# A change to a kernel

A Trainium2 kernel in raw Bass. Each change is traced through the code before it is run; then its result is given, and at the end why.

## The inputs

From the reference program:

~~~python
kernel_name = 'mk_adaln_ffn_d1_seqx_r4_7a4c13'
~~~

The reference program's inputs, by name, type and shape:

~~~text
x: float32 [32, 256, 256]
fside_BxSxS_0: float32 [32, 256, 256]
itok_B_0_5: int32 [32]
L0_cond_braak_embed: float32 [6, 256]
L0_ffn_norm_w: float32 [256]
L0_ffn_w1: float32 [1024, 256]
L0_ffn_w3: float32 [1024, 256]
L0_ffn_w2: float32 [256, 1024]
L0_ffn_gate_w: float32 [8, 256]
L0_ffn_a1: float32 [8, 16, 256]
L0_ffn_b1: float32 [8, 1024, 16]
L0_ffn_a3: float32 [8, 16, 256]
L0_ffn_b3: float32 [8, 1024, 16]
L0_ffn_a2: float32 [8, 16, 1024]
L0_ffn_b2: float32 [8, 256, 16]
~~~

## The kernel

This version passes the check below. Parts that the changes do not touch are left out, as marked.

~~~python
from contextlib import ExitStack
import concourse.bass as bass
from concourse import mybir
from concourse.alu_op_type import AluOpType as ALU
F32 = mybir.dt.float32
F32R = mybir.dt.float32r
BF16 = mybir.dt.bfloat16
I32 = mybir.dt.int32
ACT = mybir.ActivationFunctionType
AXIS = mybir.AxisListType
P = 128
BATCH, S, D = 32, 256, 256
F, E, R = 1024, 8, 16
STAGES = 6
ER = E * R
SC = S // P
DC = D // P
FC = F // P
TILE = 512
KT = TILE // P
TILES = BATCH * S // TILE
COLS = BATCH * SC
SCALING = 32.0 / 16.0
EPS = 1e-06
RING = 4
GROUP = 4
GCOLS = GROUP * SC
RSQRT_SEED = float(0x5F3759DF)
def adaln_moe_ffn(nc, x, side, itok, embed, norm_w, w1, w3, w2, gate_w, a1, b1, a3, b3, a2, b2, out):
    ctx = ExitStack()
    with ctx:
        def sem(name):
            return ctx.enter_context(nc.semaphore(name))
        def sems(name, n):
            return [sem(f"{name}{k}") for k in range(n)]
        def sb(stack, name, shape, dt=F32):
            return stack.enter_context(nc.sbuf_tensor(name, shape, dt))
        bank = [ctx.enter_context(nc.psum_tensor(f"bank{k}", [P, 512], F32)) for k in range(8)]
        t_scratch = nc.dram_tensor("t_scratch", [BATCH * P, DC * S], F32, kind="Internal").ap()
        hot_scratch = nc.dram_tensor("hot_scratch", [2, E, COLS, P], BF16, kind="Internal").ap()
        scale_scratch = nc.dram_tensor("scale_scratch", [2, COLS, P], F32, kind="Internal").ap()
# ... lines 42 to 45 left out
        def split(name, shape, stack=ctx):
            return sb(stack, name + "_hi", shape, F32R), sb(stack, name + "_lo", shape, F32R)
# ... lines 48 to 134 left out
        y_scaled = sb(late, "y_scaled", [P, KT // 2, D])
# ... lines 136 to 143 left out
        b_ordered = sem("b_ordered")
        wT_ready = sem("wT_ready")
        w_hi_ready = sem("w_hi_ready")
        w_lo_ready = sem("w_lo_ready")
        bias_ready = sem("bias_ready")
        bias_copied = sem("bias_copied")
        seq_loaded = sems("seq_loaded", RING)
        q_ready = sem("q_ready")
        qkT_ready = sem("qkT_ready")
        qT_hi_ready = sem("qT_hi_ready")
        kT_hi_ready = sem("kT_hi_ready")
        qkT_lo_ready = sem("qkT_lo_ready")
        scores_ready = sem("scores_ready")
        max_ready = sem("max_ready")
        prob_ready = sem("prob_ready")
        value_hi_ready = sem("value_hi_ready")
        value_lo_ready = sem("value_lo_ready")
        probT_ready = sem("probT_ready")
        probT_hi_ready = sem("probT_hi_ready")
        probT_lo_ready = sem("probT_lo_ready")
        o_ready = sem("o_ready")
        oT_copied = sem("oT_copied")
        oT_squared = sem("oT_squared")
        sq_summed = sem("sq_summed")
        gate_ready = sem("gate_ready")
        eps_ready = sem("eps_ready")
        gate_read = sem("gate_read")
        t_stored = sems("t_stored", 2)
        route_chain = sem("route_chain")
        gap_ready = sem("gap_ready")
        rho_ready = sem("rho_ready")
        scales_ready = sem("scales_ready")
        rows_ready = sem("rows_ready")
        rows_copied = sem("rows_copied")
        rows_stored = sem("rows_stored")
        tile_loaded = sems("tile_loaded", 2)
        x_loaded = sems("x_loaded", 2)
        out_stored = sems("out_stored", 2)
        rt_ready = sem("rt_ready")
        t_scaled_ready = sem("t_scaled_ready")
        t_hi_ready = sem("t_hi_ready")
        t_lo_ready = sem("t_lo_ready")
        u_ready = sem("u_ready")
        v_ready = sem("v_ready")
        v_hi_ready = sem("v_hi_ready")
        v_lo_ready = sem("v_lo_ready")
        h1_first = sem("h1_first")
        h3_first = sem("h3_first")
        h1_second = sem("h1_second")
        h3_second = sem("h3_second")
        silu_a_ready = sem("silu_a_ready")
        silu_b_ready = sem("silu_b_ready")
        act_a_ready = sem("act_a_ready")
        act_b_ready = sem("act_b_ready")
        act_br_ready = sem("act_br_ready")
        act_s_ready = sem("act_s_ready")
        s_hi_ready = sem("s_hi_ready")
        br_hi_ready = sem("br_hi_ready")
        down_in_ready = sem("down_in_ready")
        down_done = sem("down_done")
        z_in_ready = sem("z_in_ready")
        z_a_ready = sem("z_a_ready")
        z_b_ready = sem("z_b_ready")
        z_ready = sem("z_ready")
        z_hi_ready = sem("z_hi_ready")
        z_lo_ready = sem("z_lo_ready")
        y_ready = sem("y_ready")
        y0_copied = sem("y0_copied")
        y1_copied = sem("y1_copied")
        yT_ready = sem("yT_ready")
        y_scaled_ready = sem("y_scaled_ready")
        out_a_ready = sem("out_a_ready")
        out_b_ready = sem("out_b_ready")
        block = ctx.enter_context(nc.Block())
        def f32(ap):
            return ap.bitcast(F32)
        jobs = []
        def nw_at(c):
            return nw[:, c:c + 1]
        a13_in = (a1_in, a3_in)
        jobs.append(([(128 * (2 * c + w), 128, a13_in[w][:, c * P:(c + 1) * P], ER)
                      for c in range(DC) for w in range(2)],
                     [(256 * c, 256, a13T[0][:, c].rearrange("p w e -> p (w e)"),
                       a13T[1][:, c].rearrange("p w e -> p (w e)"), nw_at(c)) for c in range(DC)]))
        for src, dst in ((w1_in, w1T), (w3_in, w3T)):
            for c in range(DC):
                for j0 in range(0, FC, 4):
                    jobs.append(([(128 * k, 128, src[:, j0 + k, c * P:(c + 1) * P], P) for k in range(4)],
                                 [(0, 512, dst[0][:, c, j0 * P:(j0 + 4) * P],
                                   dst[1][:, c, j0 * P:(j0 + 4) * P], nw_at(c))]))
        for src, dst in ((b1_by_j, b1T), (b3_by_j, b3T)):
            for j0 in range(0, FC, 4):
                jobs.append(([(128 * k, 128, src[:, j0 + k].rearrange("p e r -> p (e r)"), P) for k in range(4)],
                             [(0, 512, dst[0][:, j0 * P:(j0 + 4) * P],
                               dst[1][:, j0 * P:(j0 + 4) * P], SCALING)]))
        for j0 in range(0, FC, 2):
            jobs.append(([(128 * (2 * k + c), 128, w2_in[:, c, j0 + k:F:FC], P)
                          for k in range(2) for c in range(DC)],
                         [(0, 512, w2T[0][:, j0:j0 + 2].rearrange("p j d -> p (j d)"),
                           w2T[1][:, j0:j0 + 2].rearrange("p j d -> p (j d)"), 1.0)]))
        for j0 in range(0, FC, 4):
            jobs.append(([(128 * k, 128, a2_in[:, j0 + k:F:FC], ER) for k in range(4)],
                         [(0, 512, a2T[0][:, j0:j0 + 4].rearrange("p j e -> p (j e)"),
                           a2T[1][:, j0:j0 + 4].rearrange("p j e -> p (j e)"), 1.0)]))
        jobs.append(([(128 * c, 128, b2_in[:, c].rearrange("p e r -> p (e r)"), P) for c in range(DC)],
                     [(0, 256, b2T[0][:, :], b2T[1][:, :], SCALING)]))
        JOBS = len(jobs)
        JOB_STEPS = range(4, 8)
        JOBS_PER_STEP = JOBS // len(JOB_STEPS)
        W_LOADS, SMALL_LOADS = 10, 4
        TILE_LOADS = 16 * 5
        def job_no(i, k):
            return (i - JOB_STEPS[0]) * JOBS_PER_STEP + k
        qT_bank, kT_bank, score_bank, probT_bank, o_bank, gate_bank, row_bank, bias_bank = bank
        w_bank = bank[6:8]
        GATE_STRIDE = 16
        def seq(g, c):
            return 4 * g + c
        def group_of(g, c, lag):
            return g + (c - lag) // GROUP
        HEAD, TAIL = range(0, 8), range(28, 32)
        LOOP = range(8, 12)
        LOOPS = (TAIL[0] - LOOP[0]) // 4
        def tile_no(g, c):
            return 2 * g + c
        def chunk_no(g, c, j=0):
            return 2 * FC * g + FC * c + j
        h1_bank, h3_bank = (bank[0], bank[2]), (bank[1], bank[3])
        y_bank, sa_bank, ba_bank = (bank[4], bank[5]), bank[6], bank[7]
        @block.sync
        def _(sp):
            x_rows = x.rearrange("b (h p) d -> (b h) p d", p=P)
            side_rows = side.rearrange("b (h p) d -> (b h) p d", p=P)
            t_seqs = t_scratch.rearrange("(b p) n -> b p n", p=P)
            out_rows = out.rearrange("b (h p) d -> (b h) p d", p=P)
            def load(g, c, ring_full=True):
                slot, i = c % RING, seq(g, c)
                if ring_full:
                    sp.wait_ge(value_lo_ready, i - RING + 1)
                sp.dma_start(x_in[slot][:, :, :], x_rows[bass.ds(SC * i, SC)].rearrange("k p d -> p k d")
                             ).then_inc(seq_loaded[slot], 16)
                sp.dma_start(kv[slot][:, :, :], side_rows[bass.ds(SC * i, SC)].rearrange("k p d -> p k d")
                             ).then_inc(seq_loaded[slot], 16)
            def store(g, c):
                sp.wait_ge(oT_copied, seq(g, c) + 1)
                sp.dma_start(t_scratch[bass.ds(P * seq(g, c), P), :], oT[c % 2][:, :]
                             ).then_inc(t_stored[c % 2], 16)
            def store_rows(r):
                sp.wait_ge(rows_copied, r + 1)
                cols = bass.ds(GCOLS * r, GCOLS)
                sp.dma_start(hot_scratch[:, :, cols].rearrange("w e c n -> (w e) c n"), hot_rows[:, :]
                             ).then_inc(rows_stored, 16)
                sp.dma_start(scale_scratch[:, cols], scale_rows[:, :]).then_inc(rows_stored, 16)
            def step(g, c):
                if not isinstance(g, int) or c + 3 < BATCH:
                    load(g, c + 3)
                store(g, c - 1)
                if c % GROUP == 3 and c >= 11:
                    store_rows(group_of(g, c, 11))
            load(0, 0, ring_full=False)
            sp.dma_start(gate_in[:, :], gate_w).then_inc(small_loaded, 16)
            sp.dma_start(nw[:, :], norm_w.rearrange("(c p) -> p c", p=P),
                         allow_slow_non_contiguous=True).then_inc(small_loaded, 16)
            sp.dma_start(embed_in[:, :], embed).then_inc(small_loaded, 16)
            sp.dma_start(itok_in[:, :], itok.partition_broadcast(STAGES)).then_inc(small_loaded, 16)
            for c in range(1, RING):
                load(0, c, ring_full=False)
            for c in HEAD[1:]:
                step(0, c)
            with sp.Fori(0, LOOPS) as g:
                for c in LOOP:
                    step(g, c)
            def load_tile(g, c, buffers_used=True):
                par, cols = c % 2, bass.ds(KT * tile_no(g, c), KT)
                if buffers_used:
                    sp.wait_ge(z_lo_ready, tile_no(g, c) - 1)
                sp.dma_start(t_in[par][:, :, :, :].rearrange("p b c s -> p b (c s)"),
                             t_seqs[bass.ds(2 * tile_no(g, c), 2)].rearrange("b p n -> p b n")
                             ).then_inc(tile_loaded[par], 16)
                for w, dst in enumerate((mask1, mask_d)):
                    rows = hot_scratch[w, :, cols].rearrange("e k n -> e (k n)").unsqueeze(1)
                    sp.dma_start(dst[par][:, :], rows.to_broadcast([E, R, TILE])).then_inc(tile_loaded[par], 16)
                for w, dst in enumerate((rho, rstd)):
                    row = scale_scratch[w, cols].rearrange("k n -> (k n)")
                    sp.dma_start(dst[par][:, :], row.partition_broadcast(P)).then_inc(tile_loaded[par], 16)
            def load_x(g, c):
                sp.dma_start(x_out[c % 2][:, :, :],
                             x_rows[bass.ds(KT * tile_no(g, c), KT)].rearrange("k p d -> p k d")
                             ).then_inc(x_loaded[c % 2], 16)
            def store_out(g, c):
                half = KT // 2
                for ready, k in ((out_a_ready, 0), (out_b_ready, half)):
                    sp.wait_ge(ready, tile_no(g, c) + 1)
                    sp.dma_start(out_rows[bass.ds(KT * tile_no(g, c) + k, half)].rearrange("k p d -> p k d"),
                                 x_out[c % 2][:, k:k + half, :]).then_inc(out_stored[c % 2], 16)
            def stored(g, c):
                sp.wait_ge(out_stored[c % 2], 32 * (g + c // 2 + 1))
            sp.wait_ge(wT_ready, JOBS)
            for k in range(2):
                sp.wait_ge(t_stored[k], 32)
            sp.wait_ge(rows_stored, 32)
            load_tile(0, 0, buffers_used=False)
            load_tile(0, 1, buffers_used=False)
            for c in TAIL:
                step(0, c)
            store(0, BATCH - 1)
            for k in range(2):
                sp.wait_ge(t_stored[k], 16 * BATCH // 2)
            sp.wait_ge(gate_ready, BATCH)
            load_x(0, 0)
            load_x(0, 1)
            store_rows(6)
            store_rows(7)
            sp.wait_ge(rows_stored, 32 * BATCH // GROUP)
            with sp.Fori(0, 7) as g:
                for c in (1, 2):
                    load_tile(g, c + 1)
                    store_out(g, c - 1)
                    stored(g, c - 1)
                    load_x(g, c + 1)
            store_out(0, TILES - 2)
            store_out(0, TILES - 1)
            stored(0, TILES - 2)
            stored(0, TILES - 1)
        @block.gpsimd
        def _(pool):
            nc.gpsimd.memset(ident[:, :], 0.0).then_inc(const_ready, 1)
            pool.wait_ge(const_ready, 1)
            nc.gpsimd.affine_select(out=ident[:, :], in_=ident[:, :], compare_op=ALU.not_equal, fill=1.0,
                                    base=0, pattern=[[-1, P]], channel_multiplier=1).then_inc(const_ready, 1)
            nc.gpsimd.memset(ones[:, :], 1.0).then_inc(const_ready, 1)
            nc.gpsimd.iota(rank_key[:, :], pattern=[[-1, E]], base=E, channel_multiplier=0,
                           allow_small_or_imprecise_dtypes=True).then_inc(const_ready, 1)
            nc.gpsimd.iota(stage_id[:, :], pattern=[[0, 1]], base=0, channel_multiplier=1,
                           allow_small_or_imprecise_dtypes=True).then_inc(const_ready, 1)
            def value_low(g, c):
                pool.wait_ge(value_hi_ready, seq(g, c) + 1)
                hi, lo = value[c % 2]
                nc.gpsimd.tensor_tensor(lo[:, :, :], kv[c % RING][:, :, :], f32(hi[:, :, :]), ALU.subtract
                                        ).then_inc(value_lo_ready, 1)
            def sum_squares(g, c):
                pool.wait_ge(oT_squared, seq(g, c) + 1)
                nc.gpsimd.tensor_tensor(sq_sum[c % 2][:, :], oT_sq[c % 2][:, 0:S], oT_sq[c % 2][:, S:2 * S], ALU.add
                                        ).then_inc(sq_summed, 1)
            def step(g, c):
                value_low(g, c)
                if c >= 1:
                    sum_squares(g, c - 1)
            for c in HEAD:
                if c == JOB_STEPS[0]:
                    pool.wait_ge(w_loaded, 16 * W_LOADS)
# ... lines 395 to 399 left out
            with pool.Fori(0, LOOPS) as g:
                for c in LOOP:
                    step(g, c)
            for c in TAIL:
                step(0, c)
            def t_low(g, c):
                pool.wait_ge(t_hi_ready, tile_no(g, c) + 1)
                nc.gpsimd.tensor_tensor(t_lo[c % 2][:, :, :], t_scaled[:, :, :], f32(t_hi[c % 2][:, :, :]),
                                        ALU.subtract).then_inc(t_lo_ready, 1)
            def v_low(g, c, k):
                pool.wait_ge(v_hi_ready, 4 * tile_no(g, c) + k + 1)
                nc.gpsimd.tensor_tensor(v_lo[k][:, :], v_full[k][:, :], f32(v_hi[k][:, :]),
                                        ALU.subtract).then_inc(v_lo_ready, 1)
            def add_residual(g, c):
                half = x_out[c % 2][:, KT // 2:KT, :]
                pool.wait_ge(y_scaled_ready, tile_no(g, c) + 1)
                pool.wait_ge(x_loaded[c % 2], 16 * (g + c // 2 + 1))
                nc.gpsimd.tensor_tensor(half, y_scaled[:, :, :], half, ALU.add).then_inc(out_b_ready, 1)
            t_low(0, 0)
            v_low(0, 0, 0)
# ... lines 420 to 425 left out
                for c in (1, 2):
                    for k in range(4):
                        v_low(g, c, k)
                    add_residual(g, c - 1)
                    t_low(g, c + 1)
            for k in range(4):
                v_low(0, TILES - 1, k)
            add_residual(0, TILES - 2)
            add_residual(0, TILES - 1)
        @block.scalar
        def _(act):
            for dst, src in ((a1_in[:, :], a1.rearrange("e r d -> (e r) d")),
                             (a3_in[:, :], a3.rearrange("e r d -> (e r) d")),
                             (w1_in[:, :, :], w1.rearrange("(p j) d -> p j d", j=FC)),
                             (w3_in[:, :, :], w3.rearrange("(p j) d -> p j d", j=FC)),
                             (b1_in[:, :, :], b1.rearrange("e (p j) r -> p e (j r)", j=FC)),
                             (b3_in[:, :, :], b3.rearrange("e (p j) r -> p e (j r)", j=FC)),
                             (w2_in[:, :, :], w2.rearrange("(c p) f -> p c f", p=P)),
                             (a2_in[:, :], a2.rearrange("e r f -> (e r) f")),
                             (b2_in[:, 0], b2[:, 0:P, :].rearrange("e p r -> p e r")),
                             (b2_in[:, 1], b2[:, P:D, :].rearrange("e p r -> p e r"))):
                act.dma_start(dst, src).then_inc(w_loaded, 16)
            act.wait_ge(gate_wT_ready, 1)
            for c in range(DC):
                last = nc.scalar.activation(gateT[:, c, :], row_bank[:, c * E:(c + 1) * E], ACT.Copy,
                                            scale=nw_at(c))
            last.then_inc(gate_w_copied, 1)
            def weight_high(i, k):
                n = job_no(i, k)
                act.wait_ge(wT_ready, n + 1)
                for col, cols, hi, lo, scale in jobs[n][1]:
                    last = nc.scalar.activation(hi, w_bank[n % 2][:, col:col + cols], ACT.Copy, scale=scale)
                last.then_inc(w_hi_ready, 1)
            def qk_high(g, c):
                act.wait_ge(qkT_ready, seq(g, c) + 1)
                nc.scalar.activation(qT[c % 2][0][:, :], qT_bank[:, :], ACT.Copy).then_inc(qT_hi_ready, 1)
                nc.scalar.activation(kT[c % 2][0][:, :], kT_bank[:, :], ACT.Copy).then_inc(kT_hi_ready, 1)
            def value_high(g, c):
                act.wait_ge(seq_loaded[c % RING], 32 * (g + c // RING + 1))
                nc.scalar.activation(value[c % 2][0][:, :, :], kv[c % RING][:, :, :], ACT.Copy
                                     ).then_inc(value_hi_ready, 1)
            def exp(g, c):
                act.wait_ge(max_ready, seq(g, c) + 1)
                for h in range(SC):
                    last = nc.scalar.activation(prob[c % 2][:, h, :], score_bank[:, h * S:(h + 1) * S], ACT.Exp,
                                                bias=neg_max[c % 2][:, h:h + 1],
                                                accum_out=row_sum[c % RING][:, h:h + 1])
                last.then_inc(prob_ready, 1)
            def probT_high(g, c):
                act.wait_ge(probT_ready, seq(g, c) + 1)
                nc.scalar.activation(probT[c % 2][0][:, :], probT_bank[:, :], ACT.Copy).then_inc(probT_hi_ready, 1)
            def copy_oT(g, c):
                act.wait_ge(o_ready, seq(g, c) + 1)
                if c >= 2:
                    act.wait_ge(t_stored[c % 2], 16 * (2 * g + c // 2))
                nc.scalar.activation(oT[c % 2][:, :], o_bank[:, :], ACT.Copy).then_inc(oT_copied, 1)
                nc.scalar.activation(oT_sq[c % 2][:, :], o_bank[:, :], ACT.Square).then_inc(oT_squared, 1)
            def exp_gap(r):
                act.wait_ge(gap_ready, r + 1)
                nc.scalar.activation(scales[:, 0, :], g_t[:, :], ACT.Exp).then_inc(rho_ready, 1)
            def copy_rows(r, src, first=False):
                act.wait_ge(rows_ready, r + 1)
                if not first:
                    act.wait_ge(rows_stored, 32 * r)
                nc.scalar.activation(hot_rows[:, :], src[:, 0:P], ACT.Copy)
                nc.scalar.activation(scale_rows[:, :], src[0:2 * GCOLS, P:2 * P], ACT.Copy).then_inc(rows_copied, 1)
            def step(g, c, jobs_here=False):
                exp(g, c)
                if jobs_here:
                    weight_high(c, 0)
                if not isinstance(g, int) or c + 1 < BATCH:
                    qk_high(g, c + 1)
                if jobs_here:
                    weight_high(c, 1)
                value_high(g, c)
                if jobs_here:
                    weight_high(c, 2)
                if c >= 1:
                    copy_oT(g, c - 1)
                if jobs_here:
                    weight_high(c, 3)
                probT_high(g, c)
                if jobs_here:
                    weight_high(c, 4)
                if c % GROUP == 1 and c >= 9:
                    exp_gap(group_of(g, c, 9))
                if c % GROUP == 2 and c >= 10:
                    copy_rows(group_of(g, c, 10), row_bank, first=isinstance(g, int) and c == 10)
            qk_high(0, 0)
            for c in HEAD:
                step(0, c, c in JOB_STEPS)
            with act.Fori(0, LOOPS) as g:
                for c in LOOP:
                    step(g, c)
            def t_high(g, c):
                act.wait_ge(t_scaled_ready, tile_no(g, c) + 1)
                nc.scalar.activation(t_hi[c % 2][:, :, :], t_scaled[:, :, :], ACT.Copy).then_inc(t_hi_ready, 1)
            def v_high(g, c, k):
                act.wait_ge(v_ready, 4 * tile_no(g, c) + k + 1)
                nc.scalar.activation(v_hi[k][:, :], v_full[k][:, :], ACT.Copy).then_inc(v_hi_ready, 1)
            def first_silu(g, c, j):
                act.wait_ge(h1_first, chunk_no(g, c, j) + 1)
                nc.scalar.activation(silu_a[j % 2][:, :], h1_bank[j % 2][:, :], ACT.Silu).then_inc(silu_a_ready, 1)
            def second_silu(g, c, j):
                act.wait_ge(h1_second, chunk_no(g, c, j) + 1)
                nc.scalar.activation(silu_b[:, :], h1_bank[j % 2][:, :], ACT.Silu).then_inc(silu_b_ready, 1)
            def down_high(g, c, j, buffer_used=True):
                n = chunk_no(g, c, j)
                if buffer_used:
                    act.wait_ge(down_done, n - 1)
                act.wait_ge(act_s_ready, n + 1)
                nc.scalar.activation(s_hi[j % 2][:, :], act_s[j % 2][:, :], ACT.Copy).then_inc(s_hi_ready, 1)
                act.wait_ge(act_br_ready, n + 1)
                nc.scalar.activation(br_hi[j % 2][:, :], act_br[j % 2][:, :], ACT.Copy).then_inc(br_hi_ready, 1)
            def z_high(g, c):
                act.wait_ge(z_ready, tile_no(g, c) + 1)
                nc.scalar.activation(z_hi[:, :], z_a[:, :], ACT.Copy).then_inc(z_hi_ready, 1)
            def copy_y0(g, c):
                act.wait_ge(y_ready, tile_no(g, c) + 1)
                nc.scalar.activation(yT[:, 0, :], y_bank[0][:, :], ACT.Copy).then_inc(y0_copied, 1)
            def scale_y(g, c, buffer_used=True):
                act.wait_ge(yT_ready, 2 * tile_no(g, c) + 1)
                act.wait_ge(rt_ready, tile_no(g, c) + 1)
                if buffer_used:
                    act.wait_ge(out_b_ready, tile_no(g, c))
                for k in range(KT // 2, KT):
                    last = nc.scalar.activation(y_scaled[:, k - KT // 2, :], h3_bank[0][:, (k % 2) * D:(k % 2 + 1) * D],
                                                ACT.Copy, scale=rt[c % 2][:, k:k + 1])
                last.then_inc(y_scaled_ready, 1)
            def act_tile(g, c, first=False, last=False):
                v_high(g, c, 0)
                v_high(g, c, 1)
                if first:
                    copy_oT(0, BATCH - 1)
                else:
                    second_silu(g, c - 1, FC - 1)
                    act.wait_ge(h3_second, chunk_no(g, c))
                v_high(g, c, 2)
                v_high(g, c, 3)
                if first:
                    exp_gap(6)
                    copy_rows(6, row_bank)
                else:
                    down_high(g, c - 1, FC - 1)
                first_silu(g, c, 0)
                if not first:
                    z_high(g, c - 1)
                for j in range(1, FC):
                    first_silu(g, c, j)
                    if j == 2 and not first:
                        copy_y0(g, c - 1)
                    second_silu(g, c, j - 1)
                    if j == 3 and first:
                        copy_rows(7, h1_bank[0])
                    if j == 3 and not first:
                        scale_y(g, c - 1)
                    down_high(g, c, j - 1, buffer_used=not (first and j < 3))
                    if j == 2 and first:
                        exp_gap(7)
                    if j == 6 and not last:
                        t_high(g, c + 1)
            for c in TAIL:
                step(0, c)
                if c == BATCH - 2:
                    t_high(0, 0)
            act_tile(0, 0, first=True)
            with act.Fori(0, 7) as g:
                for c in (1, 2):
                    act_tile(g, c)
            end = TILES - 1
            act_tile(0, end, last=True)
            second_silu(0, end, FC - 1)
            down_high(0, end, FC - 1)
            z_high(0, end)
            copy_y0(0, end)
            scale_y(0, end)
        @block.vector
        def _(dve):
            dve.wait_ge(small_loaded, 16 * SMALL_LOADS)
            dve.wait_ge(const_ready, 5)
            nc.vector.tensor_copy(itok_f[:, :], itok_in[:, :]).then_inc(stage_ready, 1)
            dve.wait_ge(stage_ready, 1)
            nc.vector.tensor_scalar(stage_hot[:, :], itok_f[:, :], stage_id[:, 0:1], None, ALU.is_equal
                                    ).then_inc(stage_ready, 1)
            dve.wait_ge(bias_ready, 1)
            nc.vector.tensor_copy(bias[:, :, :].rearrange("p h b -> p (h b)"), bias_bank[:, 0:SC * BATCH]
                                  ).then_inc(bias_copied, 1)
            dve.wait_ge(bias_copied, 1)
            def weight_low(i, k):
                n = job_no(i, k)
                dve.wait_ge(w_hi_ready, n + 1)
                for col, cols, hi, lo, scale in jobs[n][1]:
                    last = nc.vector.scalar_tensor_tensor(lo, w_bank[n % 2][:, col:col + cols], scale, f32(hi),
                                                          ALU.mult, ALU.subtract)
                last.then_inc(w_lo_ready, 1)
            def add_bias(g, c, buffer_used=True):
                if buffer_used:
                    dve.wait_ge(qkT_ready, seq(g, c) - 1)
                dve.wait_ge(seq_loaded[c % RING], 32 * (g + c // RING + 1))
                for h in range(SC):
                    last = nc.vector.tensor_scalar(q[c % 2][:, h, :], x_in[c % RING][:, h, :],
                                                   bias[:, h, bass.ds(seq(g, c), 1)], None, ALU.add)
                last.then_inc(q_ready, 1)
            def qk_low(g, c):
                dve.wait_ge(qT_hi_ready, seq(g, c) + 1)
                nc.vector.tensor_tensor(qT[c % 2][1][:, :], qT_bank[:, :], f32(qT[c % 2][0][:, :]), ALU.subtract)
                dve.wait_ge(kT_hi_ready, seq(g, c) + 1)
                nc.vector.tensor_tensor(kT[c % 2][1][:, :], kT_bank[:, :], f32(kT[c % 2][0][:, :]), ALU.subtract
                                        ).then_inc(qkT_lo_ready, 1)
            def row_max(g, c):
                dve.wait_ge(scores_ready, seq(g, c) + 1)
                nc.vector.tensor_reduce(neg_max[c % 2][:, :], score_bank[:, :].rearrange("p (h t) -> p h t", h=SC),
                                        AXIS.X, ALU.max, negate=True).then_inc(max_ready, 1)
            def probT_low(g, c):
                dve.wait_ge(probT_hi_ready, seq(g, c) + 1)
                nc.vector.tensor_tensor(probT[c % 2][1][:, :], probT_bank[:, :], f32(probT[c % 2][0][:, :]),
                                        ALU.subtract).then_inc(probT_lo_ready, 1)
            def keep_gate(g, c):
                dve.wait_ge(gate_ready, seq(g, c) + 1)
                r = row_sum[c % RING]
                col = SC * (c % GROUP)
                nc.vector.scalar_tensor_tensor(eps_r2[:, :], r[:, :], EPS, r[:, :], ALU.mult, ALU.mult
                                               ).then_inc(eps_ready, 1)
                dve.wait_ge(eps_ready, seq(g, c) + 1)
                halves = gate_bank[:, 0:SC * GATE_STRIDE].rearrange("p (h n) -> p h n", h=SC)
                nc.vector.scalar_tensor_tensor(mean_sq[:, col:col + SC], halves[:, :, E], 1.0 / D,
                                               eps_r2[:, :], ALU.mult, ALU.add)
                nc.vector.tensor_scalar(logits[:, col:col + SC, :], halves[:, :, 0:E], 1.0, None,
                                        ALU.mult).then_inc(gate_read, 1)
            ROUTE_OPS = 30
            def link(r, k, ins):
                ins.then_inc(route_chain, 1)
                dve.wait_ge(route_chain, ROUTE_OPS * r + k)
            def bcast(ap):
                return ap.unsqueeze(2).to_broadcast([P, GCOLS, E])
            rank = rank_key[:, :].unsqueeze(1).to_broadcast([P, GCOLS, E])
            def pick(r, k, best, hot):
                link(r, k, nc.vector.tensor_reduce(best[:, :], g_logits[:, :, :], AXIS.X, ALU.max))
                link(r, k + 1, nc.vector.tensor_tensor(g_key[:, :, :], g_logits[:, :, :], bcast(best[:, :]), ALU.is_equal))
                link(r, k + 2, nc.vector.tensor_tensor(g_key[:, :, :], g_key[:, :, :], rank, ALU.mult))
                link(r, k + 3, nc.vector.tensor_reduce(g_best[:, :], g_key[:, :, :], AXIS.X, ALU.max))
                link(r, k + 4, nc.vector.tensor_tensor(hot[:, :, :], g_key[:, :, :], bcast(g_best[:, :]), ALU.is_equal))
            def route_first(g, c):
                r = group_of(g, c, 6)
                dve.wait_ge(gate_read, GROUP * r + GROUP)
                link(r, 1, nc.vector.tensor_copy(g_logits[:, :, :], logits[:, :, :]))
                link(r, 2, nc.vector.tensor_copy(g_z[:, :], mean_sq[:, :]))
                pick(r, 3, g_top1, g_hot1)
            def route_second(g, c, first=False):
                r = group_of(g, c, 7)
                link(r, 8, nc.vector.scalar_tensor_tensor(g_logits[:, :, :], g_hot1[:, :, :], -3.0e38,
                                                          g_logits[:, :, :], ALU.mult, ALU.add))
                pick(r, 9, g_top2, g_hot2)
                if not first:
                    dve.wait_ge(rows_ready, r)
                link(r, 14, nc.vector.tensor_copy(hots[:, 0].rearrange("p e c -> p c e"), g_hot1[:, :, :]))
                link(r, 15, nc.vector.tensor_tensor(hots[:, 1].rearrange("p e c -> p c e"), g_hot2[:, :, :], g_hot1[:, :, :], ALU.subtract))
            def route_rstd(g, c):
                r = group_of(g, c, 8)
                y_bits, z_bits = g_y[:, :].bitcast(I32), g_z[:, :].bitcast(I32)
                link(r, 16, nc.vector.tensor_scalar(y_bits, z_bits, 1, None, ALU.logical_shift_right))
                link(r, 17, nc.vector.tensor_scalar(y_bits, y_bits, -1.0, RSQRT_SEED, ALU.mult, ALU.add))
                for n in range(3):
                    target = scales[:, 1] if n == 2 else g_y[:, :]
                    link(r, 18 + 3 * n, nc.vector.tensor_tensor(g_t[:, :], g_y[:, :], g_y[:, :], ALU.mult))
                    link(r, 19 + 3 * n, nc.vector.scalar_tensor_tensor(g_t[:, :], g_t[:, :], -0.5, g_z[:, :],
                                                                       ALU.mult, ALU.mult))
                    link(r, 20 + 3 * n, nc.vector.scalar_tensor_tensor(target, g_t[:, :], 1.5, g_y[:, :],
                                                                       ALU.add, ALU.mult))
            def route_gap(g, c):
                r = group_of(g, c, 9)
                link(r, 27, nc.vector.tensor_tensor(g_t[:, :], g_top2[:, :], g_top1[:, :], ALU.subtract))
                nc.vector.tensor_tensor(g_t[:, :], g_t[:, :], scales[:, 1], ALU.mult).then_inc(gap_ready, 1)
            def route_weight(g, c):
                r = group_of(g, c, 10)
                dve.wait_ge(rho_ready, r + 1)
                link(r, 28, nc.vector.tensor_scalar(g_y[:, :], scales[:, 0], 1.0, None, ALU.add))
                link(r, 29, nc.vector.reciprocal(g_y[:, :], g_y[:, :]))
                link(r, 30, nc.vector.tensor_scalar(w_first[:, bass.ds(GCOLS * r, GCOLS)], g_y[:, :], 1.0, None, ALU.mult))
            def route_part(g, c):
                if c % GROUP == 2 and c >= 10:
                    route_weight(g, c)
                if c % GROUP == 2 and c >= 6:
                    route_first(g, c)
                if c % GROUP == 3 and c >= 7:
                    route_second(g, c, first=isinstance(g, int) and c == 7)
                if c % GROUP == 0 and c >= 8:
                    route_rstd(g, c)
                if c % GROUP == 1 and c >= 9:
                    route_gap(g, c)
            def step(g, c, jobs_here=False):
                row_max(g, c)
                if jobs_here:
                    weight_low(c, 0)
                if not isinstance(g, int) or c + 1 < BATCH:
                    qk_low(g, c + 1)
# ... lines 722 to 733 left out
                if jobs_here:
                    weight_low(c, 4)
            add_bias(0, 0, buffer_used=False)
            add_bias(0, 1, buffer_used=False)
            qk_low(0, 0)
            for c in HEAD:
                step(0, c, c in JOB_STEPS)
            with dve.Fori(0, LOOPS) as g:
                for c in LOOP:
                    step(g, c)
            def scale_t(g, c, buffer_used=True):
                dve.wait_ge(tile_loaded[c % 2], TILE_LOADS * (g + c // 2 + 1))
                if buffer_used:
                    dve.wait_ge(t_lo_ready, tile_no(g, c))
                for dc in range(DC):
                    last = nc.vector.tensor_tensor(t_scaled[:, dc, :].rearrange("p (b s) -> p b s", b=2),
                                                   t_in[c % 2][:, :, dc, :],
                                                   rstd[c % 2][:, :].rearrange("p (b s) -> p b s", b=2), ALU.mult)
                last.then_inc(t_scaled_ready, 1)
            def load_weight(g, c, buffer_used=True):
                if buffer_used:
                    dve.wait_ge(out_a_ready, tile_no(g, c) - 1)
                    dve.wait_ge(y_scaled_ready, tile_no(g, c) - 1)
                nc.vector.tensor_scalar(rt[c % 2][:, :], w_first[:, bass.ds(KT * tile_no(g, c), KT)], 1.0, None,
                                        ALU.mult).then_inc(rt_ready, 1)
            def mask_u(g, c, first=False):
                dve.wait_ge(u_ready, tile_no(g, c) + 1)
                if first:
                    dve.wait_ge(value_lo_ready, BATCH)
                else:
                    dve.wait_ge(v_lo_ready, 4 * tile_no(g, c))
                for k in range(4):
                    u = (h1_bank[0], h3_bank[0])[k % 2]
                    m = (mask1, mask_d)[k // 2][c % 2]
                    nc.vector.tensor_tensor(v_full[k][:, :], u[:, :], m[:, :], ALU.mult).then_inc(v_ready, 1)
            def first_act(g, c, j):
                dve.wait_ge(h3_first, chunk_no(g, c, j) + 1)
                dve.wait_ge(silu_a_ready, chunk_no(g, c, j) + 1)
                nc.vector.tensor_tensor(act_a[j % 2][:, :], silu_a[j % 2][:, :], h3_bank[j % 2][:, :], ALU.mult
                                        ).then_inc(act_a_ready, 1)
# ... lines 774 to 786 left out
            def down_low(g, c, j):
                n = chunk_no(g, c, j)
                dve.wait_ge(s_hi_ready, n + 1)
                nc.vector.tensor_tensor(s_lo[j % 2][:, :], act_s[j % 2][:, :], f32(s_hi[j % 2][:, :]), ALU.subtract)
                dve.wait_ge(br_hi_ready, n + 1)
                nc.vector.tensor_tensor(br_lo[j % 2][:, :], act_br[j % 2][:, :], f32(br_hi[j % 2][:, :]), ALU.subtract
                                        ).then_inc(down_in_ready, 1)
            def mask_z(g, c):
                n = tile_no(g, c) + 1
                dve.wait_ge(z_in_ready, n)
                nc.vector.tensor_tensor(z_b[:, :], ba_bank[:, :], mask_d[c % 2][:, :], ALU.mult).then_inc(z_b_ready, 1)
                nc.vector.tensor_tensor(z_a[:, :], sa_bank[:, :], mask1[c % 2][:, :], ALU.mult).then_inc(z_a_ready, 1)
                dve.wait_ge(z_b_ready, n)
                dve.wait_ge(z_a_ready, n)
                nc.vector.tensor_tensor(z_a[:, :], z_a[:, :], z_b[:, :], ALU.add).then_inc(z_ready, 1)
                dve.wait_ge(z_hi_ready, n)
                nc.vector.tensor_tensor(z_lo[:, :], z_a[:, :], f32(z_hi[:, :]), ALU.subtract).then_inc(z_lo_ready, 1)
            def copy_y1(g, c):
                dve.wait_ge(y_ready, tile_no(g, c) + 1)
                nc.vector.tensor_copy(yT[:, 1, :], y_bank[1][:, :]).then_inc(y1_copied, 1)
            def add_residual(g, c):
                dve.wait_ge(yT_ready, 2 * tile_no(g, c) + 2)
                dve.wait_ge(x_loaded[c % 2], 16 * (g + c // 2 + 1))
                for k in range(KT // 2):
                    last = nc.vector.scalar_tensor_tensor(x_out[c % 2][:, k, :], h1_bank[0][:, k * D:(k + 1) * D],
                                                          rt[c % 2][:, k:k + 1], x_out[c % 2][:, k, :],
                                                          ALU.mult, ALU.add)
                last.then_inc(out_a_ready, 1)
            def dve_tile(g, c, first=False, last=False):
# ... lines 816 to 825 left out
                for j in range(1, FC):
# ... lines 827 to 832 left out
                    if j == 5 and not last:
                        scale_t(g, c + 1)
                        load_weight(g, c + 1, buffer_used=not first)
                    down_low(g, c, j - 1)
                    if j == 1 and first:
# ... lines 838 to 843 left out
                    if j == 4 and first:
                        route_weight(0, 38)
                        for k in range(2):
                            dve.wait_ge(t_stored[k], 16 * BATCH // 2)
            for c in TAIL:
                step(0, c)
                if c == BATCH - 2:
                    scale_t(0, 0, buffer_used=False)
                    load_weight(0, 0, buffer_used=False)
            route_rstd(0, 32)
            keep_gate(0, BATCH - 2)
            dve_tile(0, 0, first=True)
            with dve.Fori(0, 7) as g:
                for c in (1, 2):
                    dve_tile(g, c)
            end = TILES - 1
            dve_tile(0, end, last=True)
            second_act(0, end, FC - 1)
            down_low(0, end, FC - 1)
            mask_z(0, end)
            copy_y1(0, end)
            add_residual(0, end)
        @block.tensor
        def _(pe):
            def product(dst, w, x_parts, start, stop, grouped=True):
                (w_hi, w_lo), (x_hi, x_lo) = w, x_parts
                nc.tensor.matmul(dst, w_hi, x_hi, start=start, stop=False, skip_group_check=not grouped)
                nc.tensor.matmul(dst, w_hi, x_lo, start=False, stop=False, skip_group_check=not grouped)
                return nc.tensor.matmul(dst, w_lo, x_hi, start=False, stop=stop, skip_group_check=not grouped)
            def at(parts, *index):
                return parts[0][index], parts[1][index]
            ALL = slice(None)
# ... lines 876 to 878 left out
            for h in range(SC):
                last = nc.tensor.matmul(bias_bank[:, h * BATCH:(h + 1) * BATCH], embed_in[:, h * P:(h + 1) * P],
                                        stage_hot[:, :], start=True, stop=True)
            last.then_inc(bias_ready, 1)
            for c in range(DC):
# ... lines 884 to 886 left out
            def weight_job(i, k):
                n = job_no(i, k)
                if n == 0:
                    pe.wait_ge(w_loaded, 16 * W_LOADS)
                    pe.wait_ge(gate_w_copied, 1)
                    pe.wait_ge(bias_copied, 1)
                    pe.wait_ge(b_ordered, 2)
                if n >= 2:
                    pe.wait_ge(w_lo_ready, n - 1)
                for col, cols, src, rows in jobs[n][0]:
                    last = nc.tensor.transpose(w_bank[n % 2][0:P, col:col + cols], src, ident[0:rows, 0:rows])
                last.then_inc(wT_ready, 1)
            def transpose_qk(g, c):
                pe.wait_ge(q_ready, seq(g, c) + 1)
                for src, dst in ((q[c % 2], qT_bank), (kv[c % RING], kT_bank)):
                    for dc in range(DC):
                        for h in range(SC):
                            last = nc.tensor.transpose(dst[:, dc * S + h * P:dc * S + (h + 1) * P],
                                                       src[:, h, dc * P:(dc + 1) * P], ident[:, :])
                last.then_inc(qkT_ready, 1)
            def scores(g, c):
                pe.wait_ge(qkT_lo_ready, seq(g, c) + 1)
                for h in range(SC):
                    for dc in range(DC):
                        last = product(score_bank[:, h * S:(h + 1) * S],
                                       at(qT[c % 2], ALL, slice(dc * S + h * P, dc * S + (h + 1) * P)),
                                       at(kT[c % 2], ALL, slice(dc * S, (dc + 1) * S)), dc == 0, dc == DC - 1)
                last.then_inc(scores_ready, 1)
            def transpose_prob(g, c):
                pe.wait_ge(prob_ready, seq(g, c) + 1)
                for tc in range(SC):
                    for h in range(SC):
                        last = nc.tensor.transpose(probT_bank[:, tc * S + h * P:tc * S + (h + 1) * P],
                                                   prob[c % 2][:, h, tc * P:(tc + 1) * P], ident[:, :])
                last.then_inc(probT_ready, 1)
            def attend(g, c):
                pe.wait_ge(value_lo_ready, seq(g, c) + 1)
                pe.wait_ge(probT_lo_ready, seq(g, c) + 1)
                for dc in range(DC):
                    for tc in range(SC):
                        last = product(o_bank[:, dc * S:(dc + 1) * S],
                                       at(value[c % 2], ALL, tc, slice(dc * P, (dc + 1) * P)),
                                       at(probT[c % 2], ALL, slice(tc * S, (tc + 1) * S)), tc == 0, tc == SC - 1)
                last.then_inc(o_ready, 1)
            def gate(g, c, first=False):
# ... lines 932 to 942 left out
                for h in range(SC):
                    col = h * GATE_STRIDE + E
                    last = nc.tensor.matmul(gate_bank[:, col:col + 1], sq_sum[c % 2][:, h * P:(h + 1) * P],
                                            ones[:, :], start=True, stop=True)
                last.then_inc(gate_ready, 1)
            def transpose_rows(r, dst):
                pe.wait_ge(rho_ready, r + 1)
                nc.tensor.transpose(dst[:, 0:P], hots[:, :, :, :].rearrange("p w e c -> p (w e c)"), ident[:, :])
                nc.tensor.transpose(dst[0:2 * GCOLS, P:2 * P], scales[:, :, :].rearrange("p w c -> p (w c)"),
                                    ident[:, :]).then_inc(rows_ready, 1)
# ... lines 953 to 978 left out
            transpose_qk(0, 0)
            for c in HEAD:
                step(0, c, c in JOB_STEPS)
            pe.wait_ge(w_lo_ready, JOBS)
            with pe.Fori(0, LOOPS) as g:
                for c in LOOP:
                    step(g, c)
            for c in TAIL:
                step(0, c)
            def low_rank(g, c):
                pe.wait_ge(t_lo_ready, tile_no(g, c) + 1)
                for w, dst in ((0, h1_bank[0]), (1, h3_bank[0])):
                    for dc in range(DC):
                        last = product(dst[:, :], at(a13T, ALL, dc, w), (t_hi[c % 2][:, dc], t_lo[c % 2][:, dc]),
                                       dc == 0, dc == DC - 1)
                last.then_inc(u_ready, 1)
            def first_expert(g, c, j):
                f = slice(j * P, (j + 1) * P)
                for wT, bT, dst, k, done in ((w1T, b1T, h1_bank[j % 2], 0, h1_first),
                                             (w3T, b3T, h3_bank[j % 2], 1, h3_first)):
                    for dc in range(DC):
                        product(dst[:, :], at(wT, ALL, dc, f), (t_hi[c % 2][:, dc], t_lo[c % 2][:, dc]), dc == 0, False)
                    if j == 0:
                        pe.wait_ge(v_lo_ready, 4 * tile_no(g, c) + k + 1)
                    product(dst[:, :], at(bT, ALL, f), (v_hi[k][:, :], v_lo[k][:, :]), False, True).then_inc(done, 1)
            def second_expert(g, c, j):
                if j == 0:
                    pe.wait_ge(v_lo_ready, 4 * tile_no(g, c) + 4)
                pe.wait_ge(act_a_ready, chunk_no(g, c, j) + 1)
                f = slice(j * P, (j + 1) * P)
                for bT, dst, k, done in ((b1T, h1_bank[j % 2], 2, h1_second), (b3T, h3_bank[j % 2], 3, h3_second)):
                    product(dst[:, :], at(bT, ALL, f), (v_hi[k][:, :], v_lo[k][:, :]), False, True, grouped=False
                            ).then_inc(done, 1)
            def down_y(g, c, j):
                pe.wait_ge(down_in_ready, chunk_no(g, c, j) + 1)
                for half in range(DC):
                    last = product(y_bank[half][:, :], at(w2T, ALL, j, slice(half * P, (half + 1) * P)),
                                   (s_hi[j % 2][:, :], s_lo[j % 2][:, :]), j == 0, False)
                return last
            def down_z(g, c, j):
                pe.wait_ge(down_in_ready, chunk_no(g, c, j) + 1)
                product(sa_bank[:, :], at(a2T, ALL, j), (s_hi[j % 2][:, :], s_lo[j % 2][:, :]), j == 0, j == FC - 1)
                return product(ba_bank[:, :], at(a2T, ALL, j), (br_hi[j % 2][:, :], br_lo[j % 2][:, :]),
                               j == 0, j == FC - 1)
            def finish_y(g, c):
                pe.wait_ge(z_lo_ready, tile_no(g, c) + 1)
                for half in range(DC):
                    last = product(y_bank[half][:, :], at(b2T, ALL, slice(half * P, (half + 1) * P)),
                                   (z_hi[:, :], z_lo[:, :]), False, True)
                last.then_inc(y_ready, 1)
            def transpose_y(g, c):
                for dst, ks in ((h3_bank[0], (2, 3)), (h1_bank[0], (0, 1))):
                    for k in ks:
                        for half in range(DC):
                            col = (k % 2) * D + half * P
                            last = nc.tensor.transpose(dst[:, col:col + P], yT[:, half, k * P:(k + 1) * P], ident[:, :])
                    last.then_inc(yT_ready, 1)
            def wait_y_copied(g, c):
                pe.wait_ge(y0_copied, tile_no(g, c) + 1)
                pe.wait_ge(y1_copied, tile_no(g, c) + 1)
            def pe_tile(g, c, first=False, last=False):
# ... lines 1040 to 1058 left out
                for j in range(1, FC):
# ... lines 1060 to 1088 left out
                    elif j >= 4:
                        down_y(g, c, j - 2)
                        down_z(g, c, j - 2).then_inc(down_done, 1)
            pe_tile(0, 0, first=True)
            with pe.Fori(0, 7) as g:
                for c in (1, 2):
                    pe_tile(g, c)
            end = TILES - 1
            pe_tile(0, end, last=True)
            second_expert(0, end, FC - 1)
            down_y(0, end, FC - 2)
            down_z(0, end, FC - 2).then_inc(down_done, 1)
            down_z(0, end, FC - 1).then_inc(z_in_ready, 1)
            down_y(0, end, FC - 1).then_inc(down_done, 1)
            finish_y(0, end)
            pe.wait_ge(act_b_ready, chunk_no(0, end, FC))
            wait_y_copied(0, end)
            transpose_y(0, end)
_INS = ['x', 'fside_BxSxS_0', 'itok_B_0_5', 'L0_cond_braak_embed', 'L0_ffn_norm_w', 'L0_ffn_w1', 'L0_ffn_w3',
        'L0_ffn_w2', 'L0_ffn_gate_w', 'L0_ffn_a1', 'L0_ffn_b1', 'L0_ffn_a3', 'L0_ffn_b3', 'L0_ffn_a2', 'L0_ffn_b2']
def kernel(**inputs):
# ... lines 1110 to 1114 left out
    for name in _INS:
        a = np.ascontiguousarray(inputs[name])
        arrays[f"in_{name}"] = a
        args.append(nc.dram_tensor(f"in_{name}", a.shape, mybir.dt.from_np(a.dtype), kind="ExternalInput").ap())
    args.append(nc.dram_tensor("out_0", (BATCH, S, D), F32, kind="ExternalOutput").ap())
# ... lines 1120 to 1123 left out
~~~

## The check

Each version is built for the chip and then run in the instruction-level simulator with its race detector on. The run must end, and the outputs must be finite and agree with the reference within bounds. A version can fail by a data race, a semaphore race, a deadlock, NaN or inf, wrong values, a read of memory that it has not written, or a refusal by the build. The simulator fills memory that was never written with NaN and refuses most reads of bytes that still belong to an earlier tile. The race detector takes semaphore waits and drains, with what follows from them, as order. Queue order serves between TensorE's matmuls and transposes, except in the row-tile case below; on another engine it does not order a compute instruction's write after an earlier compute instruction's read, whatever the distance. It also counts as data races, when nothing orders them, two engines on one PSUM bank and 32-partition quadrant, reads included; two matmuls from different row tiles of one tiling mode into one bank and quadrant; and two Pool instructions in which different Q7 cores both read or both write the same 16 partitions, the cores being counted from each operand's start partition. A wait on an engine's compute instruction covers its earlier compute instructions. Most reads of SBUF or PSUM bytes last written under another tensor's name are refused, padding included.

## Change 1, to the kernel above

~~~diff
--- before.py
+++ after.py
@@ -261,8 +261,8 @@
             return 4 * g + c
         def group_of(g, c, lag):
             return g + (c - lag) // GROUP
-        HEAD, TAIL = range(0, 8), range(28, 32)
-        LOOP = range(8, 12)
+        HEAD, TAIL = range(0, 12), range(28, 32)
+        LOOP = range(12, 16)
         LOOPS = (TAIL[0] - LOOP[0]) // 4
         def tile_no(g, c):
             return 2 * g + c
@@ -543,11 +543,9 @@
             def copy_y0(g, c):
                 act.wait_ge(y_ready, tile_no(g, c) + 1)
                 nc.scalar.activation(yT[:, 0, :], y_bank[0][:, :], ACT.Copy).then_inc(y0_copied, 1)
-            def scale_y(g, c, buffer_used=True):
+            def scale_y(g, c):
                 act.wait_ge(yT_ready, 2 * tile_no(g, c) + 1)
                 act.wait_ge(rt_ready, tile_no(g, c) + 1)
-                if buffer_used:
-                    act.wait_ge(out_b_ready, tile_no(g, c))
                 for k in range(KT // 2, KT):
                     last = nc.scalar.activation(y_scaled[:, k - KT // 2, :], h3_bank[0][:, (k % 2) * D:(k % 2 + 1) * D],
                                                 ACT.Copy, scale=rt[c % 2][:, k:k + 1])
~~~

### Trace

1. Hunks.
 - Hunk 1: `HEAD` becomes 0..11, `LOOP` becomes 12..15, and `LOOPS` = (28-12)/4 = 4. It touches every first-phase step: the rings, `t_stored`, the `rows_*` semaphores, `row_bank` and `w_bank`.
 - Hunk 2: `scale_y` loses its parameter and `act.wait_ge(out_b_ready, tile_no(g, c))`. It touches `y_scaled`, a single buffer.

2. Does the new loop cover each sequence once? `seq(g, c)` = 4g+c. Trip g=0 gives 12..15, g=1 gives 16..19 and g=3 gives 24..27; `TAIL` starts at 28. SP, Pool, ACT, DVE and PE all use the same ranges. Slots `c % RING` for 12..15 are 0..3, as sequence mod 4 requires.

3. Do the counts hold? `value_high` at 12 waits 32*(0+3+1)=128: the fourth pair of loads into slot 0 (0, 4, 8, 12). `copy_oT(g, 11)` waits 16*(2g+5); at g=0 the odd stores before 11 are 1, 3, 5, 7, 9, so 80 is right. In the last trip (g=3) that sequence is 23, preceded by 11 odd stores, and 16*(6+5)=176.

4. Routing groups: in HEAD, c=8 and 9 give r=0. At c=10 `route_first` has r=1 and `route_weight` r=0; at c=11 `route_second` has r=1 and `store_rows` r=0. In the loop, `route_first` at c=14 has (14-6)//4=2, so r=g+2. `exp_gap` at c=13 has r=g+1. TAIL gives `store_rows` r=5 at 31, then 6 and 7 follow explicitly. No group is skipped.

5. `first` for `copy_rows` becomes true at c=10 in HEAD. The dropped wait was `rows_stored` >= 0. At c=14, g=0 the wait is 32, met by `store_rows(0)` at 11. `route_second` at c=7 keeps its flag.

6. `pe.wait_ge(w_lo_ready, JOBS)` now stands after steps 8..11. Can `transpose_rows(0, ...)` write `row_bank` (bank 6, also `w_bank[0]`) before the last weight jobs are read? There are 1+8+4+4+2+1=20 jobs, five per step over 4..7. The transpose waits `rho_ready` >= 1. That comes from `exp_gap(0)`, which waits `gap_ready` from DVE at step 9, issued after every `weight_low` of steps 4..7. ACT's `weight_high` calls also come before `exp_gap(0)`. Since a wait on an engine's compute instruction covers its earlier compute instructions, both readers are ordered before the write. Parts of PE's `step` are left out; this chain does not use them.

7. Hunk 2: ACT writes `y_scaled` for tile n in `scale_y`, and Pool reads tile n-1 in `add_residual`, incrementing `out_b_ready`. What still orders the overwrite after the read? Remaining waits are `yT_ready` >= 2n+1 and `rt_ready` >= n+1.

8. Middle trip, n=7: `scale_y` of 7 is in `act_tile` of 8. Earlier there, `v_high` waits `v_ready` >= 33, from DVE `mask_u` of 8. That waits `u_ready` >= 9, from PE `low_rank` of 8, which waits `t_lo_ready` >= 9. Pool issues `t_low` of 8 after `add_residual` of 6, so that read is covered. For n=1, `t_low` of 2 likewise follows `add_residual` of 0. For n=14, the last Pool trip (g=6, c=2) does `add_residual` of 13 and then `t_low` of 15: covered.

9. Last one, n=15: ACT runs `scale_y(0, end)` after `act_tile`. Pool's tail is four `v_low` of tile 15, `add_residual(0, TILES - 2)`, `add_residual(0, TILES - 1)`. There is no `t_low` of 16. Pool's read of tile 14 comes after its last `v_lo_ready`, so the only increment that covers it is `out_b_ready`.

10. Can another engine carry `out_b_ready` back? SP waits on it in `store_out` for tile 14, but after its loop, and issues no further `load_x`. The printed DVE end (`mask_z`, `copy_y1`, `add_residual`) waits `x_loaded`, already issued. `load_weight` waits only `out_a_ready` and `y_scaled_ready`. PE's end waits `act_a_ready`, `down_in_ready`, `z_lo_ready`, `act_b_ready`, `y0_copied` and `y1_copied`. Parts of `dve_tile` and `pe_tile` are left out; the printed lines show no path.

11. Does elapsed time serve instead? Much work separates the two, but the Trainium skill's architecture overview states that engines run in parallel and synchronise only through semaphores. Between two engines, the detector takes only waits and drains, with what follows from them, as order.

12. Weighing: hunk 1 closes through steps 2 to 6. Hunk 2 closes for n=1..14 through `t_lo_ready`, but at n=15 the ACT write of `y_scaled` stands unordered against Pool's read for tile 14. No wait loses an incrementer, hunk 2 only removes a wait and hunk 1 keeps each engine's steps in the same order, so no hang arises. The forecast is a data race on SBUF at the end of the run.

Verdict before the run: it fails with a data race (chance of passing: 6 in 100).

### Result

The version failed with a data race.

~~~text
RaceCondition: Single-core race (core 0)
WRITE(y_scaled) without proper synchronization with prior op READ(y_scaled) which is Pool instruction #171, but this WRITE is only synchronized with Pool instructions through #170.
Prior Instruction I-602 :  PL TensorTensor wait:S[x_loaded0]>=128 out=[dt.float32@x_out0_set+512:[[1024, 128], [1, 512]]] in=[dt.float32@y_scaled_set:[[512, 128], [1, 512]], dt.float32@x_out0_set+512:[[1024, 128], [1, 512]]] op=AluOpType.add  update:S[out_b_ready]++1
Current Instruction I-1458 : ACT Activation wait:S[rt_ready]>=16 out=[dt.float32@y_scaled_set:[[512, 128], [1, 256]]] in=[dt.float32@bank1_set:[[512, 128], [1, 256]], 0, dt.float32@rt1_set+2:[[4, 128], [1, 1]], 0] func=ActivationFunctionType.Copy 
~~~

## Trying a fix

Step 9 found this. I-602, the Pool read waiting `x_loaded0` >= 128, is `add_residual(0, TILES - 2)`; I-1458, waiting `rt_ready` >= 16, is `scale_y(0, end)`. ACT is ordered only through Pool #170, one short of #171. A wait for 15 on `out_b_ready` must stand before that final write.

~~~diff
--- before.py
+++ after.py
@@ -597,4 +597,5 @@
             z_high(0, end)
             copy_y0(0, end)
+            act.wait_ge(out_b_ready, end)
             scale_y(0, end)
         @block.vector
~~~

`end` is 15, so the wait counts `add_residual` for tiles 0 to 14, including the read of #171. Pool can reach it: tile 14 needs `y_scaled_ready` >= 15, which ACT gives inside `act_tile(0, end, last=True)`, before the new wait. Tile 15's increment follows `y_scaled_ready` >= 16, hence the wait. Earlier tiles keep the `t_lo_ready` chain. The remaining risk is a second race from either hunk that the first report hid. Chance of passing: 93 in 100.

The patched version passed the check.

The run confirms that one wait, for 15 on `out_b_ready`, satisfies the check with both hunks otherwise kept; the patched version was not run on a chip. The patch cures the fault. It gives up only the overlap of Pool's tile 14 residual with ACT's final `scale_y`. The same wait inside `scale_y`, behind a flag for the last tile, would serve too. Neither hunk was tested alone.

## Why change 1 failed

The rule is the check's: on a single buffer, one engine's read has to be ordered by waits or drains before another engine's overwrite. Before the change, `act.wait_ge(out_b_ready, tile_no(g, c))` in `scale_y` gave that order for every tile, the last one included.

On a chip the hazard is real: the Trainium skill's architecture page says that engines run in parallel and synchronise only through semaphores. An early overwrite would corrupt tile 14's second half. ACT does most of a tile's work in between, so a hit is likely rare (not run).

The trace in hindsight. The forecast was right, and by the real cause. Step 9 decided it: "There is no `t_low` of 16". Step 8 holds as well: the patched version leaves tiles 1 to 14 without the direct wait and passes.

Steps 6 and 10 touched left-out lines of `step`, `dve_tile` and `pe_tile` and said so. The message settles step 10's doubt: no hidden path covered the read. The patched version still has hunk 1's new `HEAD` and `LOOP`, and its pass supports steps 2 to 6. No second fault was named.

To carry over. When a buffer-reuse wait is removed because another chain seems to imply it, follow that chain through the last trip and the epilogue, where the instruction that carried it, here the next tile's `t_low`, may no longer be issued.
